# A change to a kernel

A Trainium2 kernel in raw Bass. Each change is traced through the code before it is run; then its result is given, and at the end why.

## The inputs

From the reference program:

~~~python
kernel_name = 'mk_conv_seq_d4_conv_nhwc768_r2_ee526c'
~~~

The reference program's inputs, by name, type and shape:

~~~text
x: float32 [2, 64, 64, 384]
L0_conv_w1: float32 [2, 8, 48, 48]
L0_conv_b1: float32 [2, 8, 48]
L0_conv_w2: float32 [2, 8, 48, 48]
L0_conv_b2: float32 [2, 8, 48]
L1_conv_ln1_g: float32 [384]
L1_conv_ln1_b: float32 [384]
L1_conv_ln2_g: float32 [384]
L1_conv_ln2_b: float32 [384]
L1_conv_w1: float32 [2, 8, 48, 48]
L1_conv_b1: float32 [2, 8, 48]
L1_conv_w2: float32 [2, 8, 48, 48]
L1_conv_b2: float32 [2, 8, 48]
L1_conv_mlp_w1: float32 [384, 1536]
L1_conv_mlp_b1: float32 [1536]
L1_conv_mlp_w2: float32 [1536, 384]
L1_conv_mlp_b2: float32 [384]
L2_conv_w1r: float32 [48, 48]
L2_conv_w1i: float32 [48, 48]
L2_conv_b1: float32 [48, 2]
L2_conv_w2r: float32 [48, 48]
L2_conv_w2i: float32 [48, 48]
L2_conv_b2: float32 [48, 2]
L3_conv_w1: float32 [8, 48, 48, 2]
L3_conv_b1: float32 [8, 48, 2]
L3_conv_w2: float32 [8, 48, 48, 2]
L3_conv_b2: float32 [8, 48, 2]
~~~

## The kernel

This version passes the check below. Parts that the changes do not touch are left out, as marked.

~~~python
from contextlib import ExitStack
import concourse.bass as bass
from concourse import mybir
ALU = mybir.AluOpType
ACT = mybir.ActivationFunctionType
F32 = mybir.dt.float32
F32R = mybir.dt.float32r
P = 128
BATCH, SIDE, CHANNELS = 2, 64, 384
BLOCKS, BLOCK = 8, 48
PAIR = 2 * BLOCK
PAIRS = CHANNELS // PAIR
ROWPAIRS = SIDE * SIDE // P
CHUNK = 4
CHUNKS = ROWPAIRS // CHUNK
HALF = SIDE // 2
HIDDEN = 4 * CHANNELS
KC, HC = CHANNELS // P, HIDDEN // P
TOKENS = 4 * P
TILES = BATCH * SIDE * SIDE // TOKENS
LAG = 2
WPART = 2 * CHANNELS
WPARTS = KC * HIDDEN // WPART
# ... lines 24 to 27 left out
(C_D1, C_ID, C_D2, C_D2A, C_D2B, C_D5, C_D5A, C_D5B, C_D6) = [P * n for n in range(9)]
C_D5P, C_D5P0, C_SIGN = 9 * P, 11 * P, 13 * P
C_COLS = 13 * P + 5
ROWS = PAIR + 1
SECOND, BIAS = ROWS, ROWS + PAIR
W_COLS = BIAS + 1
# ... lines 34 to 40 stand in the diff
        self.index, self.kh = index, kh
        self.forward, self.inverse = forward, inverse
        self.act, self.shrink, self.norm = act, shrink, norm
        if kh == SIDE:
            self.groups = [(0, 1, 1, [(0, SIDE, C_D2A, [0]), (SIDE, SIDE, C_D2B, [0])],
                            [(0, 0, C_D5A, P, 0, True, False), (1, 0, C_D5B, P, 0, False, True)])]
# ... lines 47 to 56 left out
        self.units = index * 2 * PAIRS
# ... lines 58 to 64 left out
def first_of(i):
    return isinstance(i, int) and i == 0
# ... lines 67 to 70 left out
    layers, base = [], 0
    for index, (kh, fwd, inv, act, shrink, norm) in enumerate([
            (SIDE, 1.0, 1.0 / (SIDE * SIDE), ACT.Relu, True, False),
            (HALF, 1.0 / SIDE, 1.0 / SIDE, ACT.Gelu, False, True),
            (SIDE, 1.0 / SIDE, 1.0 / SIDE, ACT.Relu, True, False),
            (SIDE, 1.0 / SIDE, 1.0 / SIDE, ACT.Relu, True, False)]):
# ... lines 77 to 79 left out
def build(nc, x, consts, spectral, ln1, lncol_in, cols, w1, w2, b2, out):
    layers = make_layers()
    with ExitStack() as ctx:
        def sb(name, shape):
            return ctx.enter_context(nc.sbuf_tensor(name, shape, F32))
# ... lines 85 to 88 left out
        after = [nc.dram_tensor(f"after_{n}", (BATCH, SIDE * SIDE, CHANNELS), F32).ap() for n in range(4)]
        layer_in = [x, after[0], after[2], after[3]]
        layer_out = [after[0], after[1], after[3], out]
        UNIT = ROWPAIRS * PAIR
        const = sb("const", [P, C_COLS])
        lnrow = sb("lnrow", [P, 2, CHANNELS])
        lncol = sb("lncol", [P, PAIRS, 2])
        gcol = sb("gcol", [P, 2])
        b2row = sb("b2row", [P, CHANNELS])
        colp = sb("colp", [P, HC + 2 * KC])
        stat = sb("stat", [P, 2, 4, 6])
        mv = sb("mv", [P, BATCH * ROWPAIRS, 2])
        rstd = sb("rstd", [P, BATCH * ROWPAIRS])
        mv2 = sb("mv2", [P, 2, 4, 2])
        rstd2 = sb("rstd2", [P, 2, 4])
        power = sb("power", [P, BATCH * ROWPAIRS])
        eps = sb("eps", [P, BATCH * ROWPAIRS])
        counts = sb("counts", [P, 4])
        w1h, w1l = sbr("w1h", [P, KC * HIDDEN]), sbr("w1l", [P, KC * HIDDEN])
        w2h, w2l = sbr("w2h", [P, KC * HIDDEN]), sbr("w2l", [P, KC * HIDDEN])
# ... lines 109 to 115 stand in the diff
            zs = sb("zs", [P, 2, 4 * PAIR])
            zf = sb("zf", [P, 2, 2, 2 * P])
            h = sb("h", [P, 2, 2, 2 * P])
            clamp = sb("clamp", [P, 4 * PAIR])
            u = sb("u", [P, 2, 2, 2 * PAIR])
            v = sb("v", [P, SIDE, 2, HALF])
            vt = sb("vt", [P, 2, CHUNK * PAIR])
# ... lines 123 to 141 stand in the diff
        F6_BANKS = (M2_BANK, F5_BANK)
        TURN_BANKS, MM1_BANKS, MM2_BANKS = (6, 7), (4, 5), (0, 1, 2, 3)
        s_const, s_wts = sem("s_const"), sem("s_wts")
        x_loaded = [[sem(f"x_loaded{b}{part}") for part in range(HALVES)] for b in range(BATCH)]
        stored = [sem("stored0"), sem("stored1")]
        w_loaded, w_ready = sem("w_loaded"), sem("w_ready")
        f1_done, t_done, f2_done, m1_done = sem("f1_done"), sem("t_done"), sem("f2_done"), sem("m1_done")
        m2_done, f5_done, tt_done, f6_done = sem("m2_done"), sem("f5_done"), sem("tt_done"), sem("f6_done")
        y_ready, z_ready, zf_ready, h_ready = sem("y_ready"), sem("z_ready"), sem("zf_ready"), sem("h_ready")
        clamped, u_ready, v_ready = sem("clamped"), sem("u_ready"), sem("v_ready")
        vt_ready, res_ready = sem("vt_ready"), sem("res_ready")
        t2_done, zs_ready = sem("t2_done"), sem("zs_ready")
        gcol_ready, shifted = sem("gcol_ready"), sem("shifted")
        centred, gained, ln_step, sum_ready = sem("centred"), sem("gained"), sem("ln_step"), sem("sum_ready")
        st_done, mv_ready, rs_step, rstd_ready = sem("st_done"), sem("mv_ready"), sem("rs_step"), sem("rstd_ready")
        wpart_loaded, wpart_high, wpart_low = sem("wpart_loaded"), sem("wpart_high"), sem("wpart_low")
        m_loaded = [sem("m_loaded0"), sem("m_loaded1")]
        m_stored = [sem("m_stored0"), sem("m_stored1")]
        st2_done, mv2_ready, rs2_step, rstd2_ready = sem("st2_done"), sem("mv2_ready"), sem("rs2_step"), sem("rstd2_ready")
        xh_ready, skip_ready = sem("xh_ready"), sem("skip_ready")
        turned, mt_ready, mt_high, mt_low = sem("turned"), sem("mt_ready"), sem("mt_high"), sem("mt_low")
        mm1_done, g_ready, g_high, g_low = sem("mm1_done"), sem("g_ready"), sem("g_high"), sem("g_low")
        mm2_done, om_ready = sem("mm2_done"), sem("om_ready")
        def basis(col, width=P):
            return const[:, col:col + width]
        def wpart(first, second, n):
# ... lines 168 to 182 stand in the diff
        @block.sync
        def _(sp):
            sp.dma_start(const[:, :], consts).then_inc(s_const, 16)
            def load_weights(L, i):
                sp.dma_start(wstage[0:ROWS, :, :],
# ... lines 188 to 194 stand in the diff
                    for part in range(HALVES):
                        load_half(L, 0, 0, part)
                    load_weights(L, 0)
                    for part in range(HALVES):
                        load_half(L, 1, 0, part)
                if L.index == 0:
                    split_loads()
                def body(i, last):
                    if not last or following:
# ... lines 204 to 228 stand in the diff
                    m = n % WPARTS
                    if n < WPARTS:
                        src = w1[m // 2 * P:(m // 2 + 1) * P, m % 2 * WPART:(m % 2 + 1) * WPART]
                    else:
# ... lines 233 to 243 stand in the diff
                            sp.dma_start(xm[:, r], tile_view(after[1], 2 * i + (2 + r))).then_inc(m_loaded[r], 16)
# ... lines 245 to 255 stand in the diff
            def f1(L, b, i, k):
                if L.norm:
                    pe.wait_ge(centred, CHUNKS * b + k + 1 + i * (2 * CHUNKS))
                    src = xn
# ... lines 260 to 266 stand in the diff
                    r = CHUNK * k + j
                    mm = pe.matmul(ps[0:PAIR, F1_BANKS[k % 2], j * P:(j + 1) * P],
                                   src[:, r * PAIR:(r + 1) * PAIR], basis(C_D1), start=True, stop=True)
                mm.then_inc(f1_done, 1)
            def post(L, b, i, t, beside):
                base = CHUNKS * (L.units + b)
                if t == 0:
                    pe.wait_ge(v_ready, L.chain + (b + 1) * L.n + i * (2 * L.n))
                    if beside:
                        pe.wait_ge(y_ready, base + 2 * CHUNKS - 1 + i * (2 * CHUNKS))
                if t < CHUNKS:
                    for j in range(CHUNK):
                        r = 2 * (CHUNK * t + j)
                        mm = pe.transpose(ps[:, TT_BANKS[t % 2], j * PAIR:(j + 1) * PAIR],
                                          v[0:PAIR, r:r + 2].rearrange("p a b c -> p (a b c)"),
                                          ident[0:PAIR, 0:PAIR])
                    mm.then_inc(tt_done, 1)
                k = t - 1
                if k >= 0:
                    pe.wait_ge(vt_ready, base + k + 1 + i * (2 * CHUNKS))
                    if k >= 2:
# ... lines 288 to 293 stand in the diff
                if before:
                    post(*before, 0, True)
                for t in range(L.n + STAGES - 1):
                    k = t - 5
                    if 0 <= k < L.n:
# ... lines 299 to 301 left out
                        for half, pos, col, width, to, first, final in L.groups[k][4]:
                            mm = pe.matmul(ps[0:PAIR, F5_BANK, to:to + width],
                                           u[:, k % 2, half, pos * PAIR:(pos + 1) * PAIR],
                                           basis(col, width), start=first, stop=final)
                        mm.then_inc(f5_done, 1)
                    k = t - 4
                    if 0 <= k < L.n:
                        pe.wait_ge(h_ready, 2 * (done + k + 1) + i * (2 * step))
                        if k == 0 and before:
                            pb = before
                            pe.wait_ge(res_ready, CHUNKS * (pb[0].units + pb[1] + 1) + pb[2] * (2 * CHUNKS))
                        npos = L.groups[k][2]
                        to = ps[:, M2_BANK, 0:npos * 2 * PAIR].rearrange("p (a q n c) -> p a q n c", a=2, q=npos, n=2)
                        for pos in range(npos):
                            for n in range(2):
                                mm = pe.matmul(to[:, :, pos, n], h[0:ROWS, k % 2, n, pos * P:(pos + 1) * P],
                                               w[0:ROWS, n, SECOND:BIAS].rearrange("p (a c) -> p a c", a=2),
                                               start=True, stop=True)
                        mm.then_inc(m2_done, 1)
# ... lines 321 to 331 left out
                    if 0 <= k < L.n:
# ... lines 333 to 337 left out
                        mm.then_inc(t2_done, 1)
                    k = t - 1
                    if 0 <= k < L.n:
# ... lines 341 to 343 left out
                        src = z[:, k % 2, :].rearrange("p (s n c) -> p s n c", n=2, c=BLOCK)
                        for ri in range(2):
                            for p0, rows, col, slots in L.groups[k][3]:
                                stop = slots[-1] + 1
                                by = slots[1] - slots[0] if len(slots) > 1 else 1
                                mm = pe.matmul(to[p0:p0 + rows, :, :, ri], basis(col + ri * SIDE, rows),
                                               src[:, slots[0]:stop:by], start=True, stop=True)
                        mm.then_inc(f2_done, 1)
                    k = t
                    if k < L.n:
                        if k == 0:
                            if L.norm:
                                pe.wait_ge(shifted, b + 1 + i * 2)
                            else:
                                pe.wait_ge(y_ready, CHUNKS * (L.units + b + 1) + i * (2 * CHUNKS))
                        s0, slots = L.groups[k][0:2]
                        for j in range(slots):
                            mm = pe.transpose(ps[:, T_BANK, j * PAIR:(j + 1) * PAIR],
                                              y[0:PAIR, s0 + j].rearrange("p a b -> p (a b)"),
                                              ident[0:PAIR, 0:PAIR])
                        mm.then_inc(t_done, 1)
                    if before and t < len(POST_BESIDE):
                        for p in POST_BESIDE[t]:
                            post(*before, p, True)
# ... lines 368 to 373 stand in the diff
                        f1(L, 0, 0, k)
                def body(i, last):
                    before = (previous, 1, PAIRS - 1) if first_of(i) else (L, 1, i - 1)
                    after = (L, 0, i + 1) if not last else (following, 0, 0)
                    chain(L, 0, i, before if before[0] else None, (L, 1, i))
                    chain(L, 1, i, (L, 0, i), after if after[0] else None)
                iterate(pe, PAIRS, body)
                if not following:
# ... lines 382 to 396 stand in the diff
                    if n >= 2:
                        pe.wait_ge(g_ready, HC * r + n - 1 + i * (2 * HC))
                    for k in range(KC):
                        at = slice(k * HIDDEN + n * P, k * HIDDEN + (n + 1) * P)
                        for m, (a, b) in enumerate([(w1h, mth), (w1h, mtl), (w1l, mth)]):
                            mm = pe.matmul(ps[:, MM1_BANKS[n % 2], :], a[:, at], b[:, r, k, :],
                                           start=k == 0 and m == 0, stop=k == KC - 1 and m == 2)
                    mm.then_inc(mm1_done, 1)
                def second(r, i, n):
                    pe.wait_ge(g_low, HC * r + n + 1 + i * (2 * HC))
                    if n == 0:
                        wait_past(pe, om_ready, 4 * r + i * 8)
                    at = slice(n * CHANNELS, (n + 1) * CHANNELS)
                    for j in range(4):
                        part = slice(j * P, (j + 1) * P)
                        for m, (a, b) in enumerate([(gh, w2h), (gh, w2l), (gl, w2h)]):
                            mm = pe.matmul(ps[:, MM2_BANKS[j], 0:CHANNELS], a[:, n % 4, part], b[:, at],
                                           start=n == 0 and m == 0, stop=n == HC - 1 and m == 2)
                        if n == HC - 1:
                            mm.then_inc(mm2_done, 1)
                def tile(r, i, following):
                    for t in range(HC + LAG):
                        if t < HC:
                            first(r, i, t)
                        if t == TURN_AT and following:
                            turn(*following)
                        if t >= LAG:
                            second(r, i, t - LAG)
# ... lines 425 to 431 stand in the diff
            token_mlp()
            spectral_layer(layers[2], None, layers[3])
            spectral_layer(layers[3], layers[2], None)
        @block.scalar
        def _(act):
            def f1(L, b, i, k):
                act.wait_ge(f1_done, CHUNKS * (L.units + b) + k + 1 + i * (2 * CHUNKS))
                r = 2 * CHUNK * k
                to = y[0:PAIR].rearrange("p k a r -> p r a k")[:, r:r + 2 * CHUNK]
                src = ps[0:PAIR, F1_BANKS[k % 2], :].rearrange("p (r a k) -> p r a k", a=2, k=HALF)
                if not L.norm:
                    act.activation(to, src, ACT.Copy).then_inc(y_ready, 1)
# ... lines 444 to 446 left out
                act.activation(to, src, ACT.Identity, scale=gcol[0:PAIR, 0:1]).then_inc(y_ready, 1)
                if k == CHUNKS - 1:
                    act.wait_ge(y_ready, CHUNKS * (L.units + b + 1) + i * (2 * CHUNKS))
                    act.activation(y[0:PAIR, 0, 0, :], y[0:PAIR, 0, 0, :], ACT.Identity,
                                   bias=gcol[0:PAIR, 1:2]).then_inc(shifted, 1)
            def post(L, b, i, t):
                if t < CHUNKS:
# ... lines 454 to 459 stand in the diff
                if before:
                    post(*before, 0)
                for t in range(L.n + STAGES - 1):
                    k = t - 5
                    if 0 <= k < L.n:
                        act.wait_ge(f5_done, done + k + 1 + i * step)
                        s0, slots = L.groups[k][0:2]
                        act.activation(v[0:PAIR].rearrange("p r a k -> p k a r")[:, s0:s0 + slots],
                                       ps[0:PAIR, F5_BANK, 0:slots * P].rearrange("p (k a r) -> p k a r", a=2, r=SIDE),
                                       ACT.Copy, scale=L.inverse).then_inc(v_ready, 1)
                    k = t - 3
                    if 0 <= k < L.n:
                        act.wait_ge(m1_done, done + k + 1 + i * step)
                        width = L.groups[k][2] * P
                        for n in range(2):
                            act.activation(h[0:ROWS, k % 2, n, 0:width],
                                           ps[0:ROWS, M1_BANK, n * 2 * P:n * 2 * P + width],
                                           L.act, bias=w[0:ROWS, n, BIAS:W_COLS]).then_inc(h_ready, 1)
                    k = t - 2
                    if 0 <= k < L.n:
                        act.wait_ge(t2_done, done + k + 1 + i * step)
                        width = L.groups[k][2] * P
                        act.activation(zf[0:PAIR, k % 2, :, 0:width],
                                       ps[0:PAIR, T2_BANK, :].rearrange("p (n m) -> p n m", n=2)[:, :, 0:width],
                                       ACT.Copy).then_inc(zf_ready, 1)
                    k = t
                    if k < L.n:
                        act.wait_ge(t_done, done + k + 1 + i * step)
                        n = L.groups[k][1] * PAIR
                        act.activation(z[:, k % 2, 0:n], ps[:, T_BANK, 0:n], ACT.Copy).then_inc(z_ready, 1)
                    if before and t < len(POST_BESIDE):
                        for p in POST_BESIDE[t]:
                            post(*before, p)
# ... lines 493 to 501 stand in the diff
                        f1(L, 0, 0, k)
                def body(i, last):
                    before = (previous, 1, PAIRS - 1) if first_of(i) else (L, 1, i - 1)
                    after = (L, 0, i + 1) if not last else (following, 0, 0)
                    chain(L, 0, i, before if before[0] else None, (L, 1, i))
                    chain(L, 1, i, (L, 0, i), after if after[0] else None)
                iterate(act, PAIRS, body)
                if not following:
# ... lines 510 to 521 stand in the diff
                    act.activation(g[:, n % 2, :], ps[:, MM1_BANKS[n % 2], :], ACT.Gelu,
                                   bias=colp[:, n:n + 1]).then_inc(g_ready, 1)
                    act.wait_ge(g_ready, HC * r + n + 1 + i * (2 * HC))
                    act.activation(gh[:, n % 4, :], g[:, n % 2, :], ACT.Copy).then_inc(g_high, 1)
                def tile(r, i, following):
                    for t in range(HC):
                        first(r, i, t)
                        if t == TURN_AT and following:
                            turn(*following)
# ... lines 531 to 541 stand in the diff
        @block.vector
        def _(dve):
            def chain(L, b, i, before, extra):
                done = L.chain + b * L.n
                step = 2 * L.n
                shrunk = done if L.index == 0 else done - 2 * PAIRS * layers[1].n
                if before:
                    post(*before, 0)
                for t in range(L.n + STAGES - 1):
                    k = t - 4
                    if 0 <= k < L.n:
# ... lines 553 to 558 left out
                        for half in range(2):
                            rows = slice(half * SIDE, (half + 1) * SIDE)
                            for ri in range(2):
                                at = slice(ri * n, (ri + 1) * n)
                                to = u[ri * SIDE:(ri + 1) * SIDE, k % 2, half, 0:n]
                                if L.shrink:
                                    ins = dve.tensor_tensor(to, ps[rows, M2_BANK, at], clamp[rows, at], ALU.subtract)
                                else:
                                    ins = dve.tensor_copy(to, ps[rows, M2_BANK, at])
                        ins.then_inc(u_ready, 1)
                    k = t - 1
                    if 0 <= k < L.n:
                        dve.wait_ge(f2_done, done + k + 1 + i * step)
                        n = L.groups[k][2] * 2 * PAIR
                        dve.tensor_scalar(zs[:, k % 2, 0:n], ps[:, F2_BANK, 0:n],
                                          L.forward, None, ALU.mult).then_inc(zs_ready, 1)
# ... lines 575 to 579 left out
            def split(n):
                dve.wait_ge(wpart_high, n + 1)
                dve.tensor_tensor(wpart(w1l, w2l, n), wraw[:, :], wpart(w1h, w2h, n),
                                  ALU.subtract).then_inc(wpart_low, 1)
            def aggregate(b, part):
                n = ROWPAIRS // HALVES
                dve.wait_ge(st_done, (2 * PAIRS - 1 + b) * ROWPAIRS)
                for r in range(b * ROWPAIRS + part * n, b * ROWPAIRS + (part + 1) * n):
                    dve.bn_aggr(mv[:, r, :], st[:, r].rearrange("p a b -> p (a b)")).then_inc(mv_ready, 1)
            def centre(b, i, k):
                if k % HALF_CHUNKS == 0:
                    dve.wait_ge(x_loaded[b][k // HALF_CHUNKS], 16 * (PAIRS + 1) + i * 16)
                if k == 0:
                    if first_of(i):
                        dve.wait_ge(mv_ready, (b + 1) * ROWPAIRS)
                        dve.wait_ge(rstd_ready, b + 1)
                    if b == 1 or not first_of(i):
                        dve.wait_ge(f1_done, CHUNKS * (layers[1].units + b) + i * (2 * CHUNKS))
# ... lines 598 to 604 stand in the diff
                base = CHUNKS * (L.units + b)
                k = t - 1
                if k == 0:
                    if L.norm:
                        dve.wait_ge(sum_ready, b + 1 + i * 2)
                    else:
                        for part in range(HALVES):
                            dve.wait_ge(x_loaded[b][part], 16 * (PAIRS * L.index + 1) + i * 16)
                    if not (L.index == 0 and first_of(i)):
                        dve.wait_ge(stored[b], 32 * PAIRS * L.index + i * 32)
# ... lines 615 to 627 stand in the diff
                            for n in range(CHUNKS // 2)}
# ... lines 629 to 641 stand in the diff
                    before = (previous, 1, PAIRS - 1) if first_of(i) else (L, 1, i - 1)
                    chain(L, 0, i, before if before[0] else None, first)
                    chain(L, 1, i, (L, 0, i), second)
                iterate(dve, PAIRS, body)
# ... lines 646 to 678 stand in the diff
                        dve.wait_ge(mm2_done, 4 * r + j + 1 + i * 8)
                        dve.tensor_tensor(om[:, r, j, :], ps[:, MM2_BANKS[j], 0:CHANNELS], xm[:, r, j, :],
                                          ALU.add).then_inc(om_ready, 1)
                def tile(r, i, following):
                    for t in range(HC):
                        split_hidden(r, i, t)
                        if following:
                            if t == TURN_AT - 5:
                                statistics(*following)
# ... lines 688 to 701 stand in the diff
            token_mlp()
            spectral_layer(layers[2], None, layers[3])
            spectral_layer(layers[3], layers[2], None)
        @block.gpsimd
        def _(pool):
# ... lines 707 to 713 stand in the diff
                real = C_SIGN + (1 if L.act == ACT.Gelu else 0)
                imag = SECOND + BLOCK
                src, to = wstage[0:ROWS], w[0:ROWS]
                pool.tensor_tensor(to[:, :, 0:BLOCK], src[:, :, 0:BLOCK],
                                   const[0:ROWS, C_SIGN:C_SIGN + 1].unsqueeze(1).to_broadcast([ROWS, 2, BLOCK]),
                                   ALU.mult).then_inc(w_ready, 1)
                pool.tensor_copy(to[:, :, BLOCK:ROWS], src[:, :, BLOCK:ROWS]).then_inc(w_ready, 1)
                pool.tensor_scalar(to[:, :, SECOND:imag], src[:, :, SECOND:imag], const[0:ROWS, real:real + 1], None,
                                   ALU.mult).then_inc(w_ready, 1)
                if L.act == ACT.Gelu:
                    pool.tensor_scalar(to[:, :, imag:BIAS], src[:, :, imag:BIAS],
                                       const[0:ROWS, C_SIGN + 2:C_SIGN + 3], None, ALU.mult).then_inc(w_ready, 1)
                else:
                    pool.tensor_copy(to[:, :, imag:BIAS], src[:, :, imag:BIAS]).then_inc(w_ready, 1)
                pool.tensor_copy(to[:, :, BIAS:], src[:, :, BIAS:]).then_inc(w_ready, 1)
            def norm_columns(i):
                if not first_of(i):
                    pool.wait_ge(shifted, i * 2)
# ... lines 732 to 738 stand in the diff
                shift = lnrow[:, 1:2, bass.ds(i * PAIR, PAIR)].to_broadcast([P, ROWPAIRS, PAIR])
                pool.wait_ge(centred, CHUNKS * (b + 1) + i * (2 * CHUNKS))
                pool.wait_ge(stored[b], 32 * PAIRS + i * 32)
                pool.tensor_tensor(rv, xo, gain, ALU.mult).then_inc(gained, 1)
                pool.wait_ge(gained, b + 1 + i * 2)
                pool.tensor_tensor(xv, xv, rv, ALU.add).then_inc(ln_step, 1)
                pool.wait_ge(ln_step, b + 1 + i * 2)
                pool.tensor_tensor(xv, xv, shift, ALU.add).then_inc(sum_ready, 1)
            def spectral_layer(L, previous, following):
                def body(i, last):
                    if L.norm:
                        gain_and_shift(1, i)
                    if not last:
                        if L.norm:
                            norm_columns(i + 1)
                        weights(L, i + 1)
                        if L.norm:
# ... lines 756 to 767 stand in the diff
            def root(b):
                at = slice(b * ROWPAIRS, (b + 1) * ROWPAIRS)
                pool.wait_ge(mv_ready, (b + 1) * ROWPAIRS)
                pool.tensor_tensor(rstd[:, at], mv[:, at, 1], eps[:, at], ALU.add).then_inc(rs_step, 1)
                pool.wait_ge(rs_step, 3 + b)
                pool.tensor_tensor(rstd[:, at], rstd[:, at], power[:, at], ALU.pow).then_inc(rstd_ready, 1)
            def token_mlp():
                def root2(r, i):
                    pool.wait_ge(mv2_ready, 4 * (r + 1) + i * 8)
                    pool.tensor_tensor(rstd2[:, r, :], mv2[:, r, :, 1], eps[:, 0:4], ALU.add).then_inc(rs2_step, 1)
                    pool.wait_ge(rs2_step, r + 1 + i * 2)
                    pool.tensor_tensor(rstd2[:, r, :], rstd2[:, r, :], power[:, 0:4], ALU.pow).then_inc(rstd2_ready, 1)
                    pool.wait_ge(xh_ready, 4 * (r + 1) + i * 8)
# ... lines 781 to 820 left out
    for row in range(2):
# ... lines 822 to 864 left out
~~~

## The check

Each version is built for the chip and then run in the instruction-level simulator with its race detector on. The run must end, and the outputs must be finite and agree with the reference within bounds. A version can fail by a data race, a semaphore race, a deadlock, NaN or inf, wrong values, a read of memory that it has not written, or a refusal by the build. The simulator fills memory that was never written with NaN and refuses most reads of bytes that still belong to an earlier tile.

## Change 1, to the kernel above

~~~diff
--- before.py
+++ after.py
@@ -34,7 +34,7 @@
 HALVES = 2
 HALF_CHUNKS = CHUNKS // HALVES
 STAGES = 6
-POST_BESIDE = ((1, 2), (3, 4), (5, 6), (7, 8))
+POST_BESIDE = ((1, 2, 3), (4, 5), (6, 7), (8,))
 F1_BESIDE = ((0,), (1,), (2, 3), (4, 5), (6, 7))
 class Layer:
     def __init__(self, index, kh, forward, inverse, act, shrink, norm, chain_base):
@@ -109,7 +109,10 @@
         with ExitStack() as scope:
             def sb(name, shape):
                 return scope.enter_context(nc.sbuf_tensor(name, shape, F32))
-            xs = sb("xs", [P, 2, UNIT])
+            with nc.sbuf_tensor("wraw", [P, WPART], F32) as wraw:
+                pass
+            xn = sb("xn", [P, UNIT])
+            xs1 = sb("xs1", [P, UNIT])
             res = sb("res", [P, 2, UNIT])
             y = sb("y", [P, HALF, 2, SIDE])
             z = sb("z", [P, 2, 4 * PAIR])
@@ -123,19 +126,18 @@
             wstage = sb("wstage", [P, 2, W_COLS])
             w = sb("w", [P, 2, W_COLS])
             st = sb("st", [P, BATCH * ROWPAIRS, PAIRS, 6])
-            with nc.sbuf_tensor("wraw", [P, WPART], F32) as wraw:
-                pass
-            xn = sb("xn", [P, UNIT])
+            xs = (sb("xs0", [P, UNIT]), xs1)
         with ExitStack() as scope:
             def sb(name, shape, dtype=F32):
                 return scope.enter_context(nc.sbuf_tensor(name, shape, dtype))
             xm = sb("xm", [P, 2, 4, CHANNELS])
+            g = sb("g", [P, 2, TOKENS])
+            gl = sb("gl", [P, 4, TOKENS], F32R)
             xh = sb("xh", [P, 2, 4, CHANNELS])
             om = sb("om", [P, 2, 4, CHANNELS])
             mt = sb("mt", [P, KC, TOKENS])
             mth, mtl = sb("mth", [P, 2, KC, TOKENS], F32R), sb("mtl", [P, 2, KC, TOKENS], F32R)
-            g = sb("g", [P, 2, TOKENS])
-            gh, gl = sb("gh", [P, 4, TOKENS], F32R), sb("gl", [P, 4, TOKENS], F32R)
+            gh = sb("gh", [P, 4, TOKENS], F32R)
         ps = ctx.enter_context(nc.psum_tensor("ps", [P, 8, 512], F32))
         T_BANK, F2_BANK, T2_BANK, M1_BANK, M2_BANK, F5_BANK = range(6)
         F1_BANKS = TT_BANKS = (6, 7)
@@ -168,15 +170,16 @@
             m = n % WPARTS
             return (first if n < WPARTS else second)[:, m * WPART:(m + 1) * WPART]
         ident = basis(C_ID)
+        SPLIT_AT = 2
         TURN_AT = 8
         def unit_view(a, b, i):
             return a[b].rearrange("(r p) c -> p r c", p=P)[:, :, bass.ds(i * PAIR, PAIR)]
         def half_view(a, b, i, part):
             n = ROWPAIRS // HALVES
             return unit_view(a, b, i)[:, part * n:(part + 1) * n]
-        def half_buffer(t, b, part):
+        def half_buffer(t, part):
             n = UNIT // HALVES
-            return t[:, b, part * n:(part + 1) * n].rearrange("p (r c) -> p r c", c=PAIR)
+            return t[:, part * n:(part + 1) * n].rearrange("p (r c) -> p r c", c=PAIR)
         def tile_view(a, n):
             return a.rearrange("b (n j p) c -> p (b n) j c", p=P, j=4)[:, bass.ds(n, 1)].rearrange("p o j c -> p (o j) c")
         block = ctx.enter_context(nc.Block())
@@ -188,7 +191,7 @@
                              spectral[L.index].rearrange("(g k) p n -> p g k n", k=2)[:, bass.ds(i, 1)]
                              .rearrange("p o k n -> p (o k) n")).then_inc(w_loaded, 16)
             def load_half(L, b, i, part):
-                sp.dma_start(half_buffer(xs, b, part),
+                sp.dma_start(half_buffer(xs[b], part),
                              half_view(layer_in[L.index], b, i, part)).then_inc(x_loaded[b][part], 16)
             def spectral_layer(L, loaded, following):
                 if not loaded:
@@ -204,25 +207,23 @@
                         sp.wait_ge(w_ready, 5 * (PAIRS * L.index + 1) + i * 5)
                         load_weights(following if last else L, 0 if last else i + 1)
                     for b in range(BATCH):
+                        if L.index == 1 and last and b == 1:
+                            sp.wait_ge(stored[0], 32 * PAIRS * (L.index + 1))
+                            sp.wait_ge(gained, 2 * PAIRS)
+                            sp.wait_ge(f1_done, CHUNKS * layers[2].units)
+                            for r in range(2):
+                                sp.dma_start(xm[:, r], tile_view(after[1], r)).then_inc(m_loaded[r], 16)
                         for part in range(HALVES):
                             sp.wait_ge(res_ready, CHUNKS * (L.units + b) + HALF_CHUNKS * (part + 1) + i * (2 * CHUNKS))
                             sp.dma_start(half_view(layer_out[L.index], b, i, part),
-                                         half_buffer(res, b, part)).then_inc(stored[b], 16)
+                                         half_buffer(res[:, b], part)).then_inc(stored[b], 16)
                             if not last:
                                 load_half(L, b, i + 1, part)
                             elif following:
                                 sp.wait_ge(stored[b], 32 * (PAIRS * L.index + 1))
                                 load_half(following, b, 0, part)
                 iterate(sp, PAIRS, body)
-                if not following:
-                    for b in range(BATCH):
-                        sp.wait_ge(stored[b], 32 * PAIRS * (L.index + 1))
             def split_loads():
-                sp.dma_start(lnrow[:, :, :], ln1.rearrange("a c -> (a c)").partition_broadcast(P)
-                             .rearrange("p (a c) -> p a c", a=2)).then_inc(s_wts, 16)
-                sp.dma_start(lncol[0:PAIR, :, :], lncol_in).then_inc(s_wts, 16)
-                sp.dma_start(b2row[:, :], b2.partition_broadcast(P)).then_inc(s_wts, 16)
-                sp.dma_start(colp[:, :], cols).then_inc(s_wts, 16)
                 for n in range(2 * WPARTS):
                     if n:
                         sp.wait_ge(wpart_low, n)
@@ -233,11 +234,21 @@
                         src = w2[2 * m * P:2 * (m + 1) * P, :].rearrange("(k p) n -> p k n", p=P)
                     dst = wraw[:, :] if n < WPARTS else wraw[:, :].rearrange("p (k n) -> p k n", k=2)
                     sp.dma_start(dst, src).then_inc(wpart_loaded, 16)
+                sp.dma_start(lnrow[:, :, :], ln1.rearrange("a c -> (a c)").partition_broadcast(P)
+                             .rearrange("p (a c) -> p a c", a=2)).then_inc(s_wts, 16)
+                sp.dma_start(lncol[0:PAIR, :, :], lncol_in).then_inc(s_wts, 16)
+                sp.dma_start(b2row[:, :], b2.partition_broadcast(P)).then_inc(s_wts, 16)
+                sp.dma_start(colp[:, :], cols).then_inc(s_wts, 16)
             def token_mlp_moves():
-                for r in range(2):
-                    sp.dma_start(xm[:, r], tile_view(after[1], r)).then_inc(m_loaded[r], 16)
+                sp.wait_ge(stored[1], 32 * PAIRS * 2)
                 def body(i, last):
                     for r in range(2):
+                        if last and r == 1:
+                            for n in range(2):
+                                sp.wait_ge(m_stored[n], 16 * TILES // (2 * BATCH))
+                            for part in range(HALVES):
+                                load_half(layers[2], 0, 0, part)
+                            load_weights(layers[2], 0)
                         sp.wait_ge(om_ready, 4 * (r + 1) + i * 8)
                         sp.dma_start(tile_view(after[2], 2 * i + r), om[:, r]).then_inc(m_stored[r], 16)
                         if not last:
@@ -245,11 +256,15 @@
                 iterate(sp, TILES // 2, body)
                 for r in range(2):
                     sp.wait_ge(m_stored[r], 16 * TILES // 2)
+                for part in range(HALVES):
+                    load_half(layers[2], 1, 0, part)
             spectral_layer(layers[0], False, layers[1])
             spectral_layer(layers[1], True, None)
             token_mlp_moves()
-            spectral_layer(layers[2], False, layers[3])
+            spectral_layer(layers[2], True, layers[3])
             spectral_layer(layers[3], True, None)
+            for b in range(BATCH):
+                sp.wait_ge(stored[b], 32 * PAIRS * 4)
         @block.tensor
         def _(pe):
             pe.wait_ge(s_const, 16)
@@ -260,7 +275,7 @@
                 else:
                     if k % HALF_CHUNKS == 0:
                         pe.wait_ge(x_loaded[b][k // HALF_CHUNKS], 16 * (PAIRS * L.index + 1) + i * 16)
-                    src = xs[:, b]
+                    src = xs[b]
                 if k >= 2:
                     pe.wait_ge(y_ready, CHUNKS * (L.units + b) + k - 1 + i * (2 * CHUNKS))
                 for j in range(CHUNK):
@@ -288,6 +303,15 @@
                         pe.wait_ge(res_ready, base + k - 1 + i * (2 * CHUNKS))
                     pe.matmul(ps[:, F6_BANKS[k % 2], 0:CHUNK * PAIR], basis(C_D6), vt[:, k % 2, :],
                               start=True, stop=True).then_inc(f6_done, 1)
+            def turn(r, i):
+                pe.wait_ge(xh_ready, 4 * (r + 1) + i * 8)
+                for k in range(KC):
+                    if k >= 2:
+                        pe.wait_ge(mt_ready, KC * r + k - 1 + i * (2 * KC))
+                    for j in range(4):
+                        mm = pe.transpose(ps[:, TURN_BANKS[k % 2], j * P:(j + 1) * P],
+                                          xh[:, r, j, k * P:(k + 1) * P], ident)
+                    mm.then_inc(turned, 1)
             def chain(L, b, i, before, after):
                 done = L.chain + b * L.n
                 step = 2 * L.n
@@ -368,6 +392,8 @@
                     if after and t >= L.n:
                         for p in F1_BESIDE[t - L.n]:
                             f1(*after, p)
+                    if L.norm and not after and t == L.n + 1:
+                        turn(0, 0)
             def spectral_layer(L, previous, following):
                 if not previous:
                     for k in range(CHUNKS):
@@ -382,15 +408,6 @@
                     for t in range(CHUNKS + 1):
                         post(L, 1, PAIRS - 1, t, False)
             def token_mlp():
-                def turn(r, i):
-                    pe.wait_ge(xh_ready, 4 * (r + 1) + i * 8)
-                    for k in range(KC):
-                        if k >= 2:
-                            pe.wait_ge(mt_ready, KC * r + k - 1 + i * (2 * KC))
-                        for j in range(4):
-                            mm = pe.transpose(ps[:, TURN_BANKS[k % 2], j * P:(j + 1) * P],
-                                              xh[:, r, j, k * P:(k + 1) * P], ident)
-                        mm.then_inc(turned, 1)
                 def first(r, i, n):
                     if n == 0:
                         pe.wait_ge(mt_low, KC * (r + 1) + i * (2 * KC))
@@ -425,7 +442,6 @@
                 def body(i, last):
                     tile(0, i, (1, i))
                     tile(1, i, None if last else (0, i + 1))
-                turn(0, 0)
                 iterate(pe, TILES // 2, body)
             spectral_layer(layers[0], None, layers[1])
             spectral_layer(layers[1], layers[0], None)
@@ -454,6 +470,12 @@
                     act.wait_ge(tt_done, CHUNKS * (L.units + b) + t + 1 + i * (2 * CHUNKS))
                     act.activation(vt[:, t % 2, :], ps[:, TT_BANKS[t % 2], 0:CHUNK * PAIR],
                                    ACT.Copy).then_inc(vt_ready, 1)
+            def turn(r, i):
+                for k in range(KC):
+                    act.wait_ge(turned, KC * r + k + 1 + i * (2 * KC))
+                    act.activation(mt[:, k, :], ps[:, TURN_BANKS[k % 2], :], ACT.Identity,
+                                   scale=colp[:, HC + k:HC + k + 1],
+                                   bias=colp[:, HC + KC + k:HC + KC + k + 1]).then_inc(mt_ready, 1)
             def chain(L, b, i, before, after):
                 done = L.chain + b * L.n
                 step = 2 * L.n
@@ -493,9 +515,12 @@
                     if after and t >= L.n:
                         for p in F1_BESIDE[t - L.n]:
                             f1(*after, p)
-                    if L.index == 0 and b == 0 and first_of(i) and t < 2 * WPARTS:
-                        act.wait_ge(wpart_loaded, 16 * (t + 1))
-                        act.activation(wpart(w1h, w2h, t), wraw[:, :], ACT.Copy).then_inc(wpart_high, 1)
+                    if L.norm and not after and t == L.n + 1:
+                        act.wait_ge(s_wts, 64)
+                        turn(0, 0)
+                    if L.index == 0 and b == 0 and first_of(i) and 0 <= t - SPLIT_AT < 2 * WPARTS:
+                        act.wait_ge(wpart_loaded, 16 * (t - SPLIT_AT + 1))
+                        act.activation(wpart(w1h, w2h, t - SPLIT_AT), wraw[:, :], ACT.Copy).then_inc(wpart_high, 1)
             def spectral_layer(L, previous, following):
                 if not previous:
                     for k in range(CHUNKS):
@@ -510,12 +535,6 @@
                     for t in range(CHUNKS + 1):
                         post(L, 1, PAIRS - 1, t)
             def token_mlp():
-                def turn(r, i):
-                    for k in range(KC):
-                        act.wait_ge(turned, KC * r + k + 1 + i * (2 * KC))
-                        act.activation(mt[:, k, :], ps[:, TURN_BANKS[k % 2], :], ACT.Identity,
-                                       scale=colp[:, HC + k:HC + k + 1],
-                                       bias=colp[:, HC + KC + k:HC + KC + k + 1]).then_inc(mt_ready, 1)
                 def first(r, i, n):
                     act.wait_ge(mm1_done, HC * r + n + 1 + i * (2 * HC))
                     wait_past(act, g_low, HC * r + n - 1 + i * (2 * HC))
@@ -531,11 +550,10 @@
                 def body(i, last):
                     tile(0, i, (1, i))
                     tile(1, i, None if last else (0, i + 1))
-                turn(0, 0)
+                act.wait_ge(res_ready, CHUNKS * layers[2].units)
                 iterate(act, TILES // 2, body)
             spectral_layer(layers[0], None, layers[1])
             spectral_layer(layers[1], layers[0], None)
-            act.wait_ge(s_wts, 64)
             token_mlp()
             spectral_layer(layers[2], None, layers[3])
             spectral_layer(layers[3], layers[2], None)
@@ -598,7 +616,7 @@
                         dve.wait_ge(gained, b + i * 2)
                 for r in range(k * CHUNK, (k + 1) * CHUNK):
                     at, row = slice(r * PAIR, (r + 1) * PAIR), b * ROWPAIRS + r
-                    ins = dve.tensor_scalar(xn[:, at], xs[:, b, at], mv[:, row, 0:1], rstd[:, row:row + 1],
+                    ins = dve.tensor_scalar(xn[:, at], xs[b][:, at], mv[:, row, 0:1], rstd[:, row:row + 1],
                                             ALU.subtract, ALU.mult)
                 ins.then_inc(centred, 1)
             def post(L, b, i, t):
@@ -615,13 +633,33 @@
                 if k >= 0:
                     dve.wait_ge(f6_done, base + k + 1 + i * (2 * CHUNKS))
                     at = slice(k * CHUNK * PAIR, (k + 1) * CHUNK * PAIR)
-                    dve.tensor_tensor(res[:, b, at], ps[:, F6_BANKS[k % 2], 0:CHUNK * PAIR], xs[:, b, at],
+                    dve.tensor_tensor(res[:, b, at], ps[:, F6_BANKS[k % 2], 0:CHUNK * PAIR], xs[b][:, at],
                                       ALU.add).then_inc(res_ready, 1)
                     if L.index == 0:
                         dve.wait_ge(res_ready, base + k + 1 + i * (2 * CHUNKS))
                         for r in range(k * CHUNK, (k + 1) * CHUNK):
                             dve.bn_stats(st[:, b * ROWPAIRS + r, i if isinstance(i, int) else bass.ds(i, 1), :],
                                          res[:, b, r * PAIR:(r + 1) * PAIR]).then_inc(st_done, 1)
+            def statistics(r, i):
+                dve.wait_ge(m_loaded[r], 16 + i * 16)
+                for j in range(4):
+                    dve.bn_stats(stat[:, r, j, :], xm[:, r, j, :]).then_inc(st2_done, 1)
+                dve.wait_ge(st2_done, 4 * (r + 1) + i * 8)
+                dve.tensor_copy(counts[:, :], stat[:, r, :, 0])
+                for j in range(4):
+                    dve.bn_aggr(mv2[:, r, j, :], stat[:, r, j, :]).then_inc(mv2_ready, 1)
+            def normalise(r, i):
+                dve.wait_ge(mv2_ready, 4 * (r + 1) + i * 8)
+                dve.wait_ge(rstd2_ready, r + 1 + i * 2)
+                for j in range(4):
+                    dve.tensor_scalar(xh[:, r, j, :], xm[:, r, j, :], mv2[:, r, j, 0:1], rstd2[:, r, j:j + 1],
+                                      ALU.subtract, ALU.mult).then_inc(xh_ready, 1)
+            def split_input(r, i, k):
+                dve.wait_ge(mt_ready, KC * r + k + 1 + i * (2 * KC))
+                dve.tensor_copy(mth[:, r, k, :], mt[:, k, :]).then_inc(mt_high, 1)
+                dve.wait_ge(mt_high, KC * r + k + 1 + i * (2 * KC))
+                dve.tensor_tensor(mtl[:, r, k, :], mt[:, k, :], mth[:, r, k, :],
+                                  ALU.subtract).then_inc(mt_low, 1)
             def spectral_layer(L, previous, following):
                 def centre_steps(b, i):
                     return {L.n - 2 + n: [lambda n=n: (centre(b, i, 2 * n), centre(b, i, 2 * n + 1))]
@@ -629,13 +667,15 @@
                 def body(i, last):
                     first, second = {}, {}
                     if L.index == 0 and first_of(i):
-                        first = {t: [lambda t=t: split(t)] for t in range(2 * WPARTS)}
+                        first = {SPLIT_AT + t: [lambda t=t: split(t)] for t in range(2 * WPARTS)}
                     if L.norm:
                         first = centre_steps(1, i)
                         if first_of(i):
                             first.update({4 + part: [lambda part=part: aggregate(1, part)] for part in range(HALVES)})
                         if not last:
                             second = centre_steps(0, i + 1)
+                        else:
+                            second = {L.n - 2: [lambda: statistics(0, 0)], L.n: [lambda: normalise(0, 0)]}
                     if L.index == 0 and last:
                         second = centre_steps(0, 0)
                         second.update({4 + part: [lambda part=part: aggregate(0, part)] for part in range(HALVES)})
@@ -646,33 +686,16 @@
                 if not following:
                     for t in range(CHUNKS + 1):
                         post(L, 1, PAIRS - 1, t)
+                        if L.norm and t < KC:
+                            split_input(0, 0, t)
             def token_mlp():
-                def statistics(r, i):
-                    dve.wait_ge(m_loaded[r], 16 + i * 16)
-                    for j in range(4):
-                        dve.bn_stats(stat[:, r, j, :], xm[:, r, j, :]).then_inc(st2_done, 1)
-                    dve.wait_ge(st2_done, 4 * (r + 1) + i * 8)
-                    dve.tensor_copy(counts[:, :], stat[:, r, :, 0])
-                    for j in range(4):
-                        dve.bn_aggr(mv2[:, r, j, :], stat[:, r, j, :]).then_inc(mv2_ready, 1)
-                def normalise(r, i):
-                    dve.wait_ge(mv2_ready, 4 * (r + 1) + i * 8)
-                    dve.wait_ge(rstd2_ready, r + 1 + i * 2)
-                    for j in range(4):
-                        dve.tensor_scalar(xh[:, r, j, :], xm[:, r, j, :], mv2[:, r, j, 0:1], rstd2[:, r, j:j + 1],
-                                          ALU.subtract, ALU.mult).then_inc(xh_ready, 1)
-                def split_input(r, i):
-                    for k in range(KC):
-                        dve.wait_ge(mt_ready, KC * r + k + 1 + i * (2 * KC))
-                        dve.tensor_copy(mth[:, r, k, :], mt[:, k, :]).then_inc(mt_high, 1)
-                        dve.wait_ge(mt_high, KC * r + k + 1 + i * (2 * KC))
-                        dve.tensor_tensor(mtl[:, r, k, :], mt[:, k, :], mth[:, r, k, :],
-                                          ALU.subtract).then_inc(mt_low, 1)
                 def split_hidden(r, i, n):
                     dve.wait_ge(g_high, HC * r + n + 1 + i * (2 * HC))
                     dve.tensor_tensor(gl[:, n % 4, :], g[:, n % 2, :], gh[:, n % 4, :],
                                       ALU.subtract).then_inc(g_low, 1)
                 def results(r, i):
+                    if r == 0 and first_of(i):
+                        dve.wait_ge(stored[1], 32 * PAIRS * 2)
                     dve.wait_ge(skip_ready, r + 1 + i * 2)
                     wait_past(dve, m_stored[r], i * 16)
                     for j in range(4):
@@ -688,14 +711,12 @@
                             if t == TURN_AT - 3:
                                 normalise(*following)
                             if t == TURN_AT:
-                                split_input(*following)
+                                for k in range(KC):
+                                    split_input(*following, k)
                     results(r, i)
                 def body(i, last):
                     tile(0, i, (1, i))
                     tile(1, i, None if last else (0, i + 1))
-                statistics(0, 0)
-                normalise(0, 0)
-                split_input(0, 0)
                 iterate(dve, TILES // 2, body)
             spectral_layer(layers[0], None, layers[1])
             spectral_layer(layers[1], layers[0], None)
@@ -707,7 +728,6 @@
             pool.memset(power[:, :], -0.5).then_inc(rs_step, 1)
             pool.memset(eps[:, :], LN_EPS).then_inc(rs_step, 1)
             pool.wait_ge(s_const, 16)
-            pool.wait_ge(s_wts, 64)
             def weights(L, i):
                 pool.wait_ge(w_loaded, 16 * (PAIRS * L.index + 1) + i * 16)
                 wait_past(pool, m2_done, L.chain + i * (2 * L.n))
@@ -732,7 +752,7 @@
                 pool.tensor_tensor(gcol[0:PAIR, :], lncol[0:PAIR, bass.ds(i, 1), :].rearrange("p o a -> p (o a)"),
                                    const[0:PAIR, C_SIGN + 3:C_SIGN + 5], ALU.mult).then_inc(gcol_ready, 1)
             def gain_and_shift(b, i):
-                xv = xs[:, b, :].rearrange("p (r c) -> p r c", c=PAIR)
+                xv = xs[b][:, :].rearrange("p (r c) -> p r c", c=PAIR)
                 xo = xn[:, :].rearrange("p (r c) -> p r c", c=PAIR)
                 rv = res[:, b, :].rearrange("p (r c) -> p r c", c=PAIR)
                 gain = lnrow[:, 0:1, bass.ds(i * PAIR, PAIR)].to_broadcast([P, ROWPAIRS, PAIR])
@@ -756,12 +776,13 @@
                             gain_and_shift(0, i + 1)
                     elif following:
                         if following.norm:
+                            pool.wait_ge(s_wts, 64)
                             norm_columns(0)
                             root(0)
                         weights(following, 0)
                         if following.norm:
+                            root(1)
                             gain_and_shift(0, 0)
-                            root(1)
                 if not previous:
                     weights(L, 0)
                 iterate(pool, PAIRS, body)
~~~

### Trace

1. The diff, hunk by hunk.
 - POST_BESIDE regrouped to (1,2,3),(4,5),(6,7),(8,), still posts 1 to 8.
 - Spectral scope: `wraw` first (aliased by what follows), then `xn`, `xs1`, `res`, and so on; `xs0` last.
 - MLP scope: order `xm`, `g`, `gl`, `xh`, `om`, `mt`, `mth`, `mtl`, `gh`.
 - SPLIT_AT = 2; `half_buffer` takes a per-batch buffer.
 - SP: `xm` loads inside layer 1's last body; `s_wts` loads moved behind the weight parts; layer 2 loads inside the MLP; final stored waits moved.
 - PE, ACT: `turn(0,0)` inside layer 1's last chain. ACT waits `res_ready` before the MLP.
 - DVE: `statistics`, `normalise` in the last chain, `split_input` in the last posts; `results` waits on `stored[1]`.
 - Pool: `s_wts` wait moved; `root(1)` before `gain_and_shift(0,0)`.

2. Spectral offsets per partition, with UNIT = 32*96 = 3072 floats = 12288 B. `wraw` is 768 floats = 3072 B, inside `xn`.
 xn 0-12288; xs1 12288-24576; res 24576-49152; y (32*2*64 = 4096 floats) 49152-65536; z 2*384*4 = 3072 to 68608; zs to 71680; zf (2*2*256*4 = 4096) to 75776; h to 79872; clamp 1536 to 81408; u (2*2*192*4 = 3072) to 84480; v (64*2*32*4 = 16384) to 100864; vt (2*384*4 = 3072) to 103936; wstage, with W_COLS = 97+96+1 = 194, 1552 to 105488; w from 105504 to 107056; st (64*4*6*4 = 6144) from 107072 to 113216; xs0 113216-125504.

3. MLP offsets. xm 2*4*384*4 = 12288: 0-12288, exactly `xn`. g 4096: to 16384; gl 8192: to 24576, together exactly `xs1`. xh 24576-36864 and om 36864-49152: `res[:,0]` and `res[:,1]`. mt (3*512*4 = 6144) 49152-55296 in `y`. mth 12288: 55296-67584, in `y` and `z` (z 65536-68608). mtl 67584-79872: z tail, zs, zf, h. gh 8192: 79872-88064: clamp, u, and v from 84480. The total does not grow, as the same tensors are permuted.

4. `xm` load over `xn`. Last readers of `xn`: f1 for (b=1, i=3) on PE and `gain_and_shift(1,3)` multiply on Pool. SP waits `gained` >= 2*PAIRS = 8, and `f1_done` >= CHUNKS*layers[2].units = 8*16 = 128, all of layer 1's f1. `centred` writes precede those reads. Data: after[1] tile 0 needs batch 0 tokens 0-511, all channels; `stored[0]` >= 32*4*2 = 256. Batch 0 stores through layer 1: 8 units, 2 halves, 16 each = 256. Tile 1 is batch 0 too. This closes; the SP wait sits at b==1 of i=3 after the b=0 stores were issued.

5. Can that block? `stored[0]` needs res of (0,3), made by post beside chain(1,3). f1 of (1,3) runs beside chain(0,3). `gained` 8 needs `stored[1]` >= 32*4+3*32 = 224, stores of (1,2), issued by the previous body. No cycle.

6. `statistics(0,0)` in DVE's second at t = L.n-2, waiting `m_loaded[0]`. DVE posts for (0,3) run beside t = 0..3 and complete res through post 8 at t=3. L.n for layer 1: KH = 32, and `centre_steps` uses L.n-2..L.n+1, while F1_BESIDE covers t>=L.n for five entries, so all t are in range. Does L.n-2 come after t=3? L.n is in left-out lines; F1 banks and post banks 6,7 are shared, so L.n >= 4 at least. Layer 1 has 32 columns of 32 rows in pairs; with 4 slots, about 8 groups. `aggregate` at 4,5 must precede L.n-2 too, as `centre` waits on `mv_ready`, so L.n-2 >= 5 or thereabouts. PE posts do not depend on the waiting DVE step once posted at t=3. Closes.

7. `normalise(0,0)` at t = L.n writes `xh` over `res[:,0]`. Readers of res[:,0]: the store DMA of (0,3) (`stored[0]` 256, which SP awaited before `m_loaded`, which DVE awaited), and Pool's `rv` use in `gain_and_shift(0,3)`, done before `sum_ready`, which post (0,3) awaited. Ordered. It waits `rstd2_ready` from Pool, whose root2 is in `token_mlp`; Pool's last body runs `gain_and_shift(1,3)`, then with last and following None goes straight to the MLP. Pool's root2 then waits `xh_ready` 4 and does a step on lines 781 on (the skip, `xm` plus bias): `skip_ready`. That touches `xm` in xn's place and `b2row`; `b2row` is covered by Pool's `s_wts` wait 64.
 Pool's `power` and `eps` are persistent. `rs_step` counts 3+b: the order root(0), root(1) is kept.

8. `turn(0,0)` on PE at t = L.n+1 uses banks 6,7. `before` posts used 6,7 (TT) and finished at t=3. `after` is None in the last chain, so no f1. The last reader of TT banks is ACT's vt copy for t=7, and PE wrote D6 after waiting `vt_ready`. PE waited `vt_ready` base+8 at post 8. Closed. Then `post(L,1,3,0)` TT transposes rewrite bank 6 after turn: turn k=0 bank 6, k=1 bank 7, k=2 bank 6. The ACT reads finish at `mt_ready` 3. PE's post t=0 waits `v_ready` for the complete unit: ACT's v copies run at k=t-5, the last at t = L.n+4, later than ACT's turn at t = L.n+1. ACT is in-order and its `v_ready` follows the turn activations in strict FIFO, so bank 6 reading has ended before. With the race detector, completion of an earlier ACT instruction is implied if engine completion is in order; ACT's queue is strict FIFO. Fine.

9. `mt` over `y`: ACT writes at t = L.n+1. The last readers of `y` are PE transposes at t<L.n; the last `t_done` was waited by ACT at t = L.n-1. Earlier ACT writers are covered too: PE waited `shifted` before those transposes, whose `t_done` ACT waited. Closed. PE's turn waits `xh_ready`; DVE normalise is at t = L.n before its t = L.n+1 work, so is there a cycle at that trip? PE turn comes at the end of t = L.n+1, needing DVE's extra at t = L.n, which needs DVE's k=t-4 and k=t-1 work at t = L.n: PE results from `m2_done` k = L.n-4 and f2 k = L.n-1, issued at t = L.n. Fine. ACT's turn needs `s_wts` 64, loaded in layer 0.

10. `split_input` in DVE's final posts, t = 0,1,2: `mth[:,0]` at 55296-61440, inside `y` only. `mt` reads ready. `mtl[:,0]` at 67584-73728 covers z tail (67584-68608), zs, and zf from 71680. Last readers: f2 (z), t2 (zs), m1 (zf), all PE. Post t=0 on DVE: k=-1, so no `f6_done` wait; split_input(0) waits `mt_ready` and then its own `mt_high`. But DVE has waited `m2_done` for all k at k=t-4, and the PE's m2 of the last k follows its m1, t2 and f2. ACT's writes of z, zf precede those reads. h at 75776-79872 is untouched. `mtl` closes.

11. Pool skip and `xm`, then `results` writes `om` (res[:,1]), guarded by `stored[1]` 256. `xh[:,1]` is 30720-36864, inside res[:,0]. `g`, `gl` over `xs1`: ACT waits `res_ready` >= 8*16 = 128, the residual adds' last reads. `gl` follows `g_high`. `gh` over v: ACT's vt/PE reads of v precede `res_ready`. `mth[:,1]` at 61440-67584 reaches z: after final posts. `xm[:,1]` has been loaded before. Good.

12. Layer 2 loads in the MLP. `load_half(layers[2],0,...)` writes `xs0` at 113216, and `load_weights` writes `wstage` 103936-105488; MLP tensors end at 88064. `xs0`'s last reads: layer 1 post (0,3), before `res_ready`; SP waited for it. `wstage` reads: `w_ready` of layer 1's last weights(1,3): SP `load_weights` ran only if not last or following, so its last wait was w_ready for i=2. Pool's weights(1,3) precede `gain_and_shift(1,3)`? Weights(L,3) are issued in body i=2 and `gained` 8 in body 3; Pool cores may skew, yet SP has waited `om_ready` values that pass through Pool's MLP steps. The m_stored wait 16*16/4 = 64: r=0 stores by i=7 are 8, r=1 by i=6 are 7.

13. Check that count. TILES = 8192/512 = 16, bodies 8, so `m_stored[r]` final = 128. TILES//(2*BATCH) = 4, so the wait is 64 per r, i.e. bodies 0..3: tiles 0-7 are batch 0. A batch has 8 tiles. The semaphore counts are ordered: more than 4 stores may have been issued on `m_stored[0]`. The suspicion: "wait >= 64" could be met by later stores' increments. At last i=7, r==1, stores up to i=7 r=0 were issued. `results` waits `wait_past(dve, m_stored[r], i*16)` before om reuse, so store i is issued only after store i-1 completed. The threshold is crossed in order. Closes.

14. Batch 1 load into `xs1` (over `g`, `gl`) after all `m_stored` 128, i.e. every matmul and result done. Layer 2 f1(L,0) writes `y` over mt and mth once x loaded: ACT's own turns gave `mt_ready`, which DVE waited before `mt_low`; DVE reads of mt, PE reads of mth and mtl precede on PE by program order. ACT's y write waits `f1_done` from PE, after all MLP matmuls; DVE's mt reads gave `mt_low`, which PE waited. Pool weights(2,0) write `w`, no overlap. DVE's layer 2 `res` writes over xh/om: batch 0 res over xh, PE finished; batch 1 over om waits `x_loaded[1]`, which follows `m_stored`. `clamp` writes over gh: left-out lines, but PE-dependent.

15. Layer 0 `xn` over `wraw`: centre(0,0) at layer 0's last body; splits are at t = 2..17 in chain (0,0) first. 2*WPARTS = 2*(3*1536/768 = 6) = 12, so t up to 13. Chain trips: layer 0 groups number L.n + 5. With 64x33 columns and paired slots, L.n is around 8 to 16. kh==SIDE has group (0,1,...) then pairs or fours: zs holds 4*PAIR, so for 32 columns, one alone plus 31 in twos gives 17 groups, or fours gives 9. `zf` width 2*P and `ps[...]` slots*P <= 512 allow 4 slots; npos 2 for kh 64 with two slots per position... Trips = L.n + 5 must be at least 14: with 9 groups, trips are 14, t 0..13, an exact fit. With 17 also fits. The old code needed 12. The SP `split_loads` wait `wpart_low`; ACT and DVE use the same SPLIT_AT. In SP, `s_wts` loads now follow part 11's issue, which waits `wpart_low` 11, before body(0). SP's body 0 gives `load_weights` for i=1 and stores; res stores of (0,0) come beside chain(1,0), and chain(0,0) needs only loads done earlier. No cycle.

16. Pool's early `s_wts` wait is gone: `lncol` and `lnrow` reads come after the new wait. `weights` uses `const` only. `root(1)` before `gain_and_shift(0,0)` waits `mv_ready` >= 64, needing aggregate(1) on DVE, placed in layer 1's first chain at t = 4, 5. Aggregate(1) waits `st_done` (8)*32, from post (1,3) of layer 0 beside chain(0,0) of layer 1, t=0..3. That needs PE chain(0,0): m1 requires `w_ready`, given before root(1). `gain_and_shift(0,0)` gives `sum_ready` 1, needed by post(0,0) beside chain(1,0). Centre(1,0) waits `gained` b+i*2 = 1 at t = L.n-2, after aggregate at 4, 5. PE f1(1,0) follows. No cycle.

17. `rstd` for centre(0,0), in layer 0's last chain, comes from root(0), which precedes. Layer 1's f1(0,0) reads `xn`, and `centred` 8 is met. Norm columns read `lncol` under `s_wts`.

18. The riskiest accesses are `xm` over `xn`, closed by the `gained` and `f1_done` waits, and the `SPLIT_AT` fit against the trip count, which rests on partly left-out groups. Nothing traced fails; the forecast is a pass.

Verdict before the run: it passes the check (chance of passing: 80 in 100).

### Result

The version failed with a data race.

~~~text
PsumBankConflict: PSUM bank conflict (core 0): DVE READ(ps) and the earlier PE WRITE(ps) both use PSUM bank 4, partitions 0-31, and nothing orders them: the earlier instruction is PE instruction #3949 and engine DVE is only synchronized with PE instructions through #3939.
Prior Instruction I-4823 :  PE Matmult out=[dt.float32@ps_set+2048:[[4096, 128], [1, 512]]] in=[dt.float32r@mth_set+1024:[[3072, 128], [1, 512]], dt.float32r@w1l_set+3072:[[4608, 128], [1, 128]]] start_tensor_calc=False stop_tensor_calc=True tile_size=(128, 128) tile_position=(0, 0)  update:S[mm1_done]++1
Current Instruction I-16837 : DVE TensorTensor wait:S[f6_done]>=127 out=[dt.float32@res_set+5376:[[6144, 128], [1, 384]]] in=[dt.float32@ps_set+2048:[[4096, 128], [1, 384]], dt.float32@xs1_set+2304:[[3072, 128], [1, 384]]] op=AluOpType.add  update:S[res_ready]++1
~~~

## Trying a fix

The DVE read is `post(L, 1, PAIRS - 1, 7)` of layer 1: `f6_done` 127 is 120 + 7, so k = 6, in `F6_BANKS[0]`, bank 4. The PE write ends `first(0, 0, 0)`: `mth` offset 1024 is k = 2, in `MM1_BANKS[0]`, also bank 4. PE entered it on `mt_low` 3 alone. DVE used to split after every post; change 1 calls `split_input(0, 0, t)` at posts 0 to 2, so `mt_low` no longer covers the later adds. PE needs `res_ready` 128, as ACT already has, for banks 4 and 5. The same slip stands at the MLP's end: layer 2's batch 0 load now precedes the last `om_ready`, so its `T_BANK` transpose can overwrite bank 0 under `results(1, 7)`. PE needs `om_ready` 4 * 16 = 64 there.

~~~diff
--- before.py
+++ after.py
@@ -443,5 +443,7 @@
                     tile(0, i, (1, i))
                     tile(1, i, None if last else (0, i + 1))
+                pe.wait_ge(res_ready, CHUNKS * layers[2].units)
                 iterate(pe, TILES // 2, body)
+                pe.wait_ge(om_ready, 4 * TILES)
             spectral_layer(layers[0], None, layers[1])
             spectral_layer(layers[1], layers[0], None)
~~~

The first wait puts every residual read of banks 4 and 5 before the MLP's first matmul; the second puts all reads of banks 0 to 3 before layer 2. Neither should deadlock: the last `f6_done` is issued before the first wait, and the last `mm2_done` before the second. Both counts are the semaphores' totals at those points. The remaining risk is a further overlap in the permuted SBUF layout or in left-out lines, which the early stop hid. Chance of passing: 85 in 100.

The patched version passed the check.

The run confirms that the patched version is clean in the simulator; it was not run on a chip. The first wait cures the reported race. No run tested the `om_ready` wait alone, so that second race rests on the code. At the end of `token_mlp` this wait also holds layer 2's first `f1` calls, which use banks 6 and 7, so their overlap with the last `results` is given up. Placed after those calls, it would still guard banks 0 to 3.

## Why change 1 failed

The deciding rule, from the message and the Trainium skill's PSUM page, is that PE and DVE may not use one bank and quadrant at once. By that page an overlap on the chip gives PSUM_COLLISION and wrong reads; a late read would also take MM1 sums. Before the change, DVE's program order protected banks 4 and 5, and the final `m_stored` waits ahead of layer 2's loads protected banks 0 to 3.

The trace in hindsight. No step visited `MM1_BANKS` against `F6_BANKS`. Step 8 checked banks 6 and 7 only. Step 10 followed `split_input` into the posts for SBUF overlaps, but never asked which wait `mt_low` used to give PE. Step 11 used ACT's `res_ready` wait of 128 for `g`, a wait that does not hold PE: the 18 matmuls of n = 0 and n = 1 need no `g_ready`, so they can fill both banks before ACT has passed it.

In the kernel before the change, `xh_ready` in PE's `turn(0, 0)` already implied that the reads of banks 4 and 5 had ended, as DVE ran `normalise(0, 0)` after its posts. The diff shows that move too.

Step 14 looked at SBUF only for layer 2's start and missed that `x_loaded[0]` no longer follows the last `m_stored`. The patched version closes that with `om_ready` 64. Step 18's claim that nothing traced fails rested on these gaps. Step 15 also first gives the splits as t = 2..17; twelve parts from t = 2 end at t = 13, as it then says, and the failure did not turn on that slip.

To carry over. When work is moved ahead of a phase boundary, list for each PSUM bank shared by the two phases each engine's last access in the old phase and the first access by another engine in the new one, and check that the new access still waits, directly or through a chain of waits, for the old one to end. A wait on another engine does not serve unless the new access depends on it.
